# A change to a kernel

A Trainium2 kernel in raw Bass. Each change is traced through the code before it is run; then its result is given, and at the end why.

## The inputs

The reference program's inputs, by name, type and shape:

~~~text
L0_attn_a_up_x: float32 [8, 256, 128]
L0_attn_a_W_up: float32 [128, 256]
L0_attn_a_b_up: float32 [256]
L0_attn_a_conv_w: float32 [128, 3]
L0_attn_a_conv_b: float32 [128]
L0_attn_a_W_delta: float32 [128, 128]
L0_attn_a_b_delta: float32 [128]
L0_attn_a_W_B: float32 [128, 64]
L0_attn_a_b_B: float32 [64]
L0_attn_a_W_C: float32 [128, 64]
L0_attn_a_b_C: float32 [64]
L0_attn_a_A_log: float32 [128, 64]
L0_attn_a_D_skip: float32 [128]
L0_attn_a_W_down: float32 [128, 128]
L0_attn_a_b_down: float32 [128]
L0_attn_b_Wq: float32 [128, 128]
L0_attn_b_Wk: float32 [128, 128]
L0_attn_b_Wv: float32 [128, 128]
L0_attn_b_Wo: float32 [128, 128]
L0_attn_b_bo: float32 [128]
L0_ffn_Wqkv: float32 [6, 128, 3072]
L0_ffn_q_scale: float32 [6, 64]
L0_ffn_k_scale: float32 [6, 64]
L0_ffn_Wo: float32 [6, 1024, 128]
L0_ffn_ln_g: float32 [6, 128]
L0_ffn_ln_b: float32 [6, 128]
L0_ffn_W1: float32 [6, 128, 682]
L0_ffn_b1: float32 [6, 682]
L0_ffn_W2: float32 [6, 341, 128]
L0_ffn_b2: float32 [6, 128]
L1_attn_a_beta: float32 [16]
L1_attn_a_Wq: float32 [128, 128]
L1_attn_a_bq: float32 [128]
L1_attn_a_Wk: float32 [128, 128]
L1_attn_a_bk: float32 [128]
L1_attn_a_Wv: float32 [128, 128]
L1_attn_a_bv: float32 [128]
L1_attn_a_Wo: float32 [128, 128]
L1_attn_a_bo: float32 [128]
L1_attn_b_Wq: float32 [128, 128]
L1_attn_b_Wk: float32 [128, 128]
L1_attn_b_Wv: float32 [128, 128]
L1_attn_b_Wo: float32 [128, 128]
L1_attn_b_bo: float32 [128]
L1_ffn_w_gate: float32 [352, 128]
L1_ffn_w_up: float32 [352, 128]
L1_ffn_w_down: float32 [128, 352]
~~~

## The kernel

This version passes the check below. Parts that the changes do not touch are left out, as marked.

~~~python
from contextlib import ExitStack
import numpy as np
import concourse.bass as bass
from concourse import mybir
F32 = mybir.dt.float32
BF16 = mybir.dt.bfloat16
U32 = mybir.dt.uint32
ACT = mybir.ActivationFunctionType
ALU = mybir.AluOpType
AX = mybir.AxisListType
P = 128
B, L, C = 8, 256, 128
# ... lines 13 to 15 left out
LN_EPS = 1e-5
def view(ap, dims, off=0):
    return bass.AP(ap.tensor, ap.offset + off, [list(ap.ap[0])] + [list(d) for d in dims])
def need(eng, sem, value):
    if isinstance(value, int) and value <= 0:
        return
    eng.wait_ge(sem, value)
# ... lines 23 to 30 left out
    def sb(self, name, shape, dt=F32):
        return self.ctx.enter_context(self.nc.sbuf_tensor(f"{self.tag}_{name}", shape, dt))
# ... lines 33 to 36 left out
class Net:
    def __init__(self, nc, dram, out, root):
# ... lines 39 to 41 left out
        self.ident = root.sb("ident", [P, P])
# ... lines 43 to 46 left out
        self.minus_half = root.sb("minus_half", [P, P // 2])
# ... lines 48 to 61 left out
def load_stream(net):
    nc = net.nc
    with Mem(nc, "load") as m:
# ... lines 65 to 72 left out
        def _(pool):
            nc.gpsimd.memset(net.ident[:, :], 0.0).then_inc(const_ok, 1)
            nc.gpsimd.memset(net.mean[:, :], 1.0 / C)
            nc.gpsimd.memset(net.ones[:, :], 1.0)
            nc.gpsimd.memset(net.minus_half[:, :], -0.5)
            pool.wait_ge(const_ok, 1)
            nc.gpsimd.affine_select(out=net.ident[:, :], in_=net.ident[:, :], compare_op=ALU.not_equal, fill=1.0,
                                    base=0, pattern=[[-1, P]], channel_multiplier=1).then_inc(ident_ok, 1)
        @block.tensor
        def _(pe):
            pe.wait_ge(ident_ok, 1)
            pe.wait_ge(x_in, 16)
            for t in range(TT):
                ins = nc.tensor.transpose(ptr[t // 4][:, t % 4 * P:(t % 4 + 1) * P], xtok[:, t, :], net.ident[:, :])
# ... lines 87 to 89 left out
        def _(act):
            act.wait_ge(ident_ok, 1)
            nc.scalar.activation(net.identb[:, :], net.ident[:, :], ACT.Copy)
        @block.vector
        def _(dve):
            dve.wait_ge(ident_ok, 1)
            nc.vector.tensor_scalar(net.center[:, :], net.ident[:, :], 1.0 / C, None, ALU.subtract)
            for j in range(BANK // P):
                nc.vector.tensor_reduce(net.pick[:, j, :], view(net.ident[:, :], [[0, P], [P * P // BANK, BANK // P]], j), AX.X, ALU.add)
# ... lines 99 to 101 left out
def store_stream(net):
    nc = net.nc
    with Mem(nc, "store") as m:
# ... lines 105 to 110 left out
        def _(pe):
            for t in range(TT):
                ins = nc.tensor.transpose(ptr[t // 4][:, t % 4 * P:(t % 4 + 1) * P],
                                          net.xT[:, t // 2, t % 2 * P:(t % 2 + 1) * P], net.ident[:, :])
# ... lines 115 to 119 left out
                dve.wait_ge(turned, q + 1)
                nc.vector.tensor_copy(xtok[:, 4 * q:4 * q + 4, :].rearrange("p t c -> p (t c)"), ptr[q][:, :]).then_inc(copied, 1)
        @block.sync
        def _(sp):
            for q in range(4):
# ... lines 125 to 131 stand in the diff
def normalise(net, tag, prefetch, beside_pool=None, beside_dve=None):
    nc = net.nc
    with Mem(nc, f"{tag}_ln") as m:
        NT = BANK // P
        NC = T // BANK
        GAP = P // NC
        sq = m.sb("sq", [P, T])
        var = m.sb("var", [P, NC, NT])
# ... lines 140 to 144 left out
        cleared, centred, squared, summed, with_eps, rooted, turned, copied, spread = (
            net.sem(f"{tag}_ln_{n}") for n in ("cleared", "centred", "squared", "summed", "with_eps", "rooted", "turned", "copied", "spread"))
        x = net.xT[:, :, :].rearrange("p b l -> p (b l)")
        z = net.zT[:, :, :].rearrange("p b l -> p (b l)")
        part = lambda t, q: t[:, q * BANK:(q + 1) * BANK]
# ... lines 150 to 155 left out
        def _(pool):
# ... lines 157 to 163 left out
            nc.gpsimd.tensor_tensor(by_tile(root[:, :]), var[:, :, :], view(net.minus_half[:, 0:1], [[NT, NC], [1, NT]]), ALU.pow).then_inc(rooted, 1)
        @block.tensor
        def _(pe):
            def centre(q):
                nc.tensor.matmul(p_cen[:, q, :], net.center[:, :], part(x, q), start=True, stop=True).then_inc(centred, 1)
# ... lines 169 to 183 left out
            nc.tensor.transpose(p_rootT, root[:, :], net.ident[:, :]).then_inc(turned, 1)
            pe.wait_ge(copied, 1)
            for pair in ((0, 1), (2, 3)):
# ... lines 187 to 190 left out
                ins.then_inc(spread, 1)
        @block.scalar
        def _(act):
            for q in range(NC):
                act.wait_ge(centred, q + 1)
                nc.scalar.activation(part(sq, q), p_cen[:, q, :], ACT.Square).then_inc(squared, 1)
            for q in range(NC):
                nc.scalar.activation(part(z, q), p_cen[:, q, :], ACT.Copy)
            act.wait_ge(turned, 1)
            nc.scalar.activation(rootT[:, :], p_rootT, ACT.Copy).then_inc(copied, 1)
        @block.vector
        def _(dve):
# ... lines 203 to 205 left out
            nc.vector.tensor_scalar(var[:, :, :], by_tile(p_var), LN_EPS, None, ALU.add).then_inc(with_eps, 1)
            dve.wait_ge(copied, 1)
            for q in range(NC):
                dve.wait_ge(spread, q // 2 + 1)
                nc.vector.tensor_tensor(part(z, q), part(z, q), p_bc[:, q, :], ALU.mult)
    net.release_past()
def softplus_exp(nc, act, s, t, chunks):
    part = lambda n, c: t[n][:, c * BANK:(c + 1) * BANK]
    for c in chunks:
        act.wait_ge(s["mag_ready"], c + 1)
        nc.scalar.activation(part("ex", c), part("mag", c), ACT.Exp, scale=-1.0).then_inc(s["ex_ready"], 1)
def softplus_ln(nc, act, s, t, chunks):
    part = lambda n, c: t[n][:, c * BANK:(c + 1) * BANK]
# ... lines 219 to 222 left out
    part = lambda n, c: t[n][:, c * BANK:(c + 1) * BANK]
# ... lines 224 to 240 left out
def mamba(net, tag):
    nc, d = net.nc, net.d
    p_ = "L0_attn_a_"
    with Mem(nc, tag) as m:
# ... lines 245 to 271 left out
        with Mem(nc, f"{tag}_in") as mi:
# ... lines 273 to 326 left out
            def _(act):
# ... lines 328 to 346 left out
                def cast(k, q):
# ... lines 348 to 351 left out
                    nc.scalar.activation(part(low[k], q), part(rest[k], q), ACT.Copy).then_inc(s[f"low{k}"], 1)
# ... lines 353 to 451 left out
        with Mem(nc, f"{tag}_scan") as ms:
# ... lines 453 to 482 left out
            def wait_product(eng, g):
                if g >= 0 and on_pool(g):
                    eng.wait_ge(s["hc_pool"], pool_count(g))
                elif g >= 0:
# ... lines 487 to 492 left out
            def _(pe):
                def spread_b(g):
# ... lines 495 to 498 left out
                    nc.tensor.matmul(p_b[g % 2][:, :], view(pick[:, n % 32:n % 32 + 1], [[0, P]]), parts[0][:, n // 32, q * BANK:(q + 1) * BANK],
                                     start=True, stop=True).then_inc(s["b_spread"], 1)
                def spread_c(g):
# ... lines 502 to 508 left out
                    nc.tensor.matmul(p_c[g % 2][:, :], view(pick[:, n % 32:n % 32 + 1], [[0, P]]), parts[1][:, n // 32, q * BANK:(q + 1) * BANK],
                                     start=True, stop=True).then_inc(s["c_spread"], 1)
                def add_y(g):
                    half, c = divmod(g, ALL)
# ... lines 513 to 515 left out
                    nc.tensor.matmul(p_y[g % CH][:, :], net.ident[:, :], hc[:, g % RING, :], start=c < CH, stop=c >= ALL - CH,
# ... lines 517 to 532 left out
            def _(act):
                act.wait_ge(s["first_ok"], 1)
                tail = lambda t, q: chunk(t, q).rearrange("p (b l) -> p b l", b=SEQ_Q)[:, :, 1:]
                def copy_b(g):
# ... lines 537 to 540 left out
                    nc.scalar.activation(b_all[:, g % AHEAD, :], p_b[g % 2][:, :], ACT.Copy).then_inc(s["b_ready"], 1)
                def decays(g):
# ... lines 543 to 545 left out
                    nc.scalar.activation(decay[g % 2][:, :].rearrange("p (b l) -> p b l", b=SEQ_Q)[:, :, 1:], tail(delta, columns(g)), ACT.Exp,
                                         scale=a_neg[:, state(g):state(g) + 1]).then_inc(s["decayed"], 1)
                def copy_c(g):
                    act.wait_ge(s["c_spread"], g + 1)
                    need(act, s["hc_pool"], pool_count(g) - 2)
                    nc.scalar.activation(c_all[:, pool_count(g) % 2, :], p_c[g % 2][:, :], ACT.Copy).then_inc(s["c_ready"], 1)
# ... lines 552 to 623 left out
QB = 64
KW = QB + WIN
PAIRS = HEADS // 2
COUPLES = 4
NU = 2 * COUPLES
# ... lines 629 to 635 stand in the diff
PAIRS_OF_BANKS = [("qk", 2, 2), ("probs", 3, 2), ("qk", 2, 3), ("probs", 3, 3), ("probs", 2, 0), ("score", 2, 1),
         ("score", 2, 2), ("score", 2, 3), ("qk", 1, 0), ("qk", 1, 1), ("probs", 2, 1), ("score", 1, 0)]
PROJECTIONS = [("v_ready", 2, 0), ("v_ready", 2, 1), ("rotated", 1, 4), ("v_ready", 2, 2), ("rotated", 1, 5), ("rotated", 1, 6),
               ("rotated", 1, 7), ("v_ready", 2, 3), ("rotated", 0, 0), ("rotated", 0, 1), ("rotated", 0, 2), ("rotated", 0, 3)]
QK_COUPLES = QK_UNITS // 2
# ... lines 641 to 644 left out
def local_transformer(net, tag):
    nc, d = net.nc, net.d
    with Mem(nc, tag) as m:
# ... lines 648 to 687 left out
            load_w2(sp, 0)
        rope = m.sb("rope", [P, DEPTH, 2, 4, DH])
        mask = m.sb("mask", [P, 2, KW])
        xs = m.sb("xs", [P, 2, L])
        kT = m.sb("kT", [P, 2, PAIRS, WIN + L])
# ... lines 693 to 699 stand in the diff
                own = qkscale[:, k, which, :]
                nc.gpsimd.tensor_tensor(rope[:, k, :, 2 * which, :], rope0[:, :, 2 * which, :],
                                        view(own, [[0, 2], [1, DH]]), ALU.mult)
                nc.gpsimd.tensor_tensor(rope[:, k, :, 2 * which + 1, :].rearrange("p t (a c) -> p t a c", a=2),
                                        rope0[:, :, 2 * which + 1, :].rearrange("p t (a c) -> p t a c", a=2),
                                        view(own, [[0, 2], [-DH // 2, 2], [1, DH // 2]], DH // 2),
# ... lines 706 to 718 left out
                                    base=-WIN, pattern=[[1, KW]], channel_multiplier=0).then_inc(s["consts"], 1)
            pool.wait_ge(s["const_in"], 16 * 3)
            for k in range(EARLY_ROPES):
                scaled_rope(k)
        def prepare_margins(dve):
# ... lines 724 to 730 stand in the diff
        normalise(net, tag, prefetch, prepare_masks, prepare_margins)
        sq = m.sb("sq", [P, 2, BANK])
        ss = m.sb("ss", [P, 2, 2 * 2 * HEADS])
        ssc = m.sb("ssc", [P, 2 * 2 * HEADS])
        rinv = m.sb("rinv", [P, 2 * 2 * HEADS])
# ... lines 736 to 745 left out
        var = m.sb("var", [P, 2])
        diag = m.sb("diag", [P, 2, P])
        xn = m.sb("xn", [P, L])
        g = m.sb("g", [P, 3, L])
        pj = [m.ps(f"pj{i}", [P, BANK]) for i in range(2)]
        fb = m.ps("fb", [P, BANK])
        tb = [[m.ps(f"tb{i}{j}", [P, BANK]) for j in range(2)] for i in range(2)]
# ... lines 753 to 759 stand in the diff
        def heads8(ap):
            return ap.rearrange("p (h c) -> p h c", c=DH)
        def pipeline(eng, iteration, at_start=lambda n: None):
            def runner(n, par):
                def run(step, lag, k):
                    if 0 <= n - lag < SEQS:
                        step(n - lag, (par + lag) % 2, k)
# ... lines 767 to 770 left out
        def before(ring, step, seq, banks):
            at = next(i for i, e in enumerate(ring) if (e[0], e[2]) == step)
# ... lines 773 to 785 left out
        def _(sp):
# ... lines 787 to 792 left out
            def move_v(b, par, _):
                sp.wait_ge(s["v_ready"], V_UNITS * b + V_UNITS)
                need(sp, s["pv_ready"], COUPLES * (b - 1))
                for place, row, source, source_row in ((3, QB, 0, 0), (2, 0, 0, QB), (2, QB, 1, 0)):
                    sp.dma_start(v[row:row + QB, par, place, :, :], v[source_row:source_row + QB, par, source, :, :]).then_inc(s[f"v_moved{b % 2}"], 16)
            def next_wo(e, par, _):
                if e % B == B - 1 and e // B + 1 < DEPTH:
                    sp.wait_ge(s["wo_ready"], e + 1)
# ... lines 801 to 824 left out
        def _(pool):
# ... lines 826 to 828 left out
            def scale(a, par, u):
                pool.wait_ge(s["root_steps"], ROOT_ALL * a + ROOT_ALL)
                pool.wait_ge(s["summed"], QK_UNITS * a + u + 1)
                r = view(rinv[:, u * 8:(u + 1) * 8], [[1, 8], [0, DH]])
                nc.gpsimd.tensor_tensor(heads8(qk[:, u, :]), heads8(qk[:, u, :]), r, ALU.mult).then_inc(s["scaled"], 1)
            def root(a, par, step):
                if step == 0:
                    pool.wait_ge(s["summed_sq"], QK_UNITS * a + QK_UNITS)
                    need(pool, s["scaled"], QK_UNITS * a)
                    nc.gpsimd.tensor_scalar(ssc[:, :], ss[:, par, :], 1e-24, None, ALU.max).then_inc(s["root_steps"], 1)
# ... lines 839 to 844 stand in the diff
                nc.gpsimd.tensor_tensor(at, at, view(rsum[:, k // 2, k % 2, 0:1], [[1, 4], [0, KW]]), ALU.mult).then_inc(s["weighted"], 1)
            def iteration(run):
                run(add_parts, 0, 0)
                run(norm_p, 2, 3)
                run(add_parts, 0, 1)
                run(scale, 1, 4)
                run(scale, 1, 5)
                run(add_parts, 0, 2)
# ... lines 853 to 858 stand in the diff
                run(norm_p, 2, 7)
                run(add_parts, 0, 4)
                run(norm_p, 1, 0)
                run(norm_p, 1, 1)
                run(add_parts, 0, 5)
# ... lines 864 to 866 left out
                run(scale, 0, 0)
                run(scale, 0, 1)
                run(add_parts, 0, 7)
                run(norm_p, 1, 2)
                run(scale, 0, 2)
                run(scale, 0, 3)
# ... lines 873 to 878 left out
        def _(pe):
# ... lines 880 to 921 left out
            def turn_probs(c, par, kk):
                banks = free_pair("probs", c, kk)
                pe.wait_ge(s["weighted"], NU * c + 2 * kk + 2)
                for h in range(2):
                    for i in range(4):
                        for low in range(2):
                            rows, at = slice(low * QB, (low + 1) * QB), (4 * h + i) * QB
                            ins = nc.tensor.transpose(banks[low][:, at:at + QB], pr[rows, (NU * c + 2 * kk + h) % PR_RING, i, :], net.ident[rows, rows])
                ins.then_inc(s["probs_turned"], 1)
            def weigh(c, par, kk):
# ... lines 932 to 935 left out
                need(pe, s["o_copied"], COUPLES * c + kk)
# ... lines 937 to 942 left out
                ins.then_inc(s["pv_ready"], 1)
            def turn_qk(b, par, j):
                banks = free_pair("qk", b, j)
                pe.wait_ge(s["scaled"], QK_UNITS * b + 2 * j + 2)
                for half in range(2):
                    for i in range(4):
                        for low in range(2):
                            rows, at = slice(low * QB, (low + 1) * QB), (4 * half + i) * QB
                            ins = nc.tensor.transpose(banks[low][:, at:at + QB], qk[rows, 2 * j + half, i * P:(i + 1) * P], net.ident[rows, rows])
                ins.then_inc(s["qk_turned"], 1)
            def out_project(e, par, part):
                pe.wait_ge(s["o_copied"], COUPLES * e + 3 + part)
# ... lines 955 to 957 left out
                for j in range(4 * part, 4 * part + 4):
                    ins = nc.tensor.matmul(fb[:, 0:L], wo[:, j, :], oT[:, j, :], start=(j == 0), stop=(j == INNER // P - 1))
                if part == 1:
                    ins.then_inc(s["wo_ready"], 1)
            def centre(e, par, _):
                pe.wait_ge(s["xs2_ready"], 2 * e + 2)
                pe.wait_ge(s["z1_ready"], e + 1)
                nc.tensor.matmul(fb[:, 0:L], net.center[:, :], xs2[:, :], start=True, stop=True).then_inc(s["centred"], 1)
            def variance(e, par, _):
                pe.wait_ge(s["squared2"], e + 1)
                for t in range(2):
                    ins = nc.tensor.matmul(fb[:, L + t:L + t + 1], sq2[:, t * P:(t + 1) * P], net.mean[:, :], start=True, stop=True)
                ins.then_inc(s["var_ready"], 1)
            def spread(e, par, _):
                pe.wait_ge(s["diag_ready"], e + 1)
                for t in range(2):
                    ins = nc.tensor.matmul(fb[:, t * P:(t + 1) * P], net.ones[:, :], diag[:, t, :], start=True, stop=True)
                ins.then_inc(s["spread"], 1)
            def up(e, par, part):
# ... lines 977 to 983 left out
                for i, (half, j) in enumerate((((1, 0), (1, 1)), ((1, 2), (0, 0)), ((0, 1), (0, 2)))[part]):
                    ins = nc.tensor.matmul(fb[0:FT[j], i * L:(i + 1) * L], w1[:, half * DIN + j * P:half * DIN + j * P + FT[j]], xn[:, :],
                                           start=True, stop=True)
                ins.then_inc(s["up_ready"], 1)
            def down(f, par, _):
                pe.wait_ge(s["g_ready"], 3 * f + 3)
                pe.wait_ge(s["w2_in"], 32 * (f // B) + 32)
                for j in range(3):
                    ins = nc.tensor.matmul(fb[:, 0:L], w2[0:FT[j], j, :], g[0:FT[j], j, :], start=(j == 0), stop=(j == 2))
                ins.then_inc(s["down_ready"], 1)
            def iteration(run):
# ... lines 995 to 1003 left out
                run(spread, 4, 0)
# ... lines 1005 to 1034 left out
        def _(act):
# ... lines 1036 to 1039 left out
            def copy_v(b, par, j):
                act.wait_ge(s["v_projected"], V_UNITS * b + j + 1)
                if j == 0:
                    need(act, s["pv_ready"], COUPLES * (b - 1))
                    if b == 0:
                        act.wait_ge(s["pad_ok"], 1)
                nc.scalar.activation(v[:, par, j // 2, j % 2 * 8:(j % 2 + 1) * 8, :], heads8(projection_bank("v_ready", j)[:, :]),
                                     ACT.Copy).then_inc(s["v_ready"], 1)
            def exps(c, par, k):
                act.wait_ge(s["maxed"], NU * c + k + 1)
                need(act, s["probs_turned"], (NU * c + k - PR_RING) // 2 + 1)
                need(act, s["sum_inv"], COUPLES * (c - 1) + k // 2 + 1)
                scores = pair_of_banks("score", k // 2)[k % 2]
                for i in range(4):
                    ins = nc.scalar.activation(pr[:, (NU * c + k) % PR_RING, i, WIN:WIN + KW], scores[:, i * KW:(i + 1) * KW], ACT.Exp,
                                               scale=-1.0, bias=nmax[:, k, i:i + 1], accum_out=esum[:, k // 2, k % 2, i:i + 1])
                ins.then_inc(s["exped"], 1)
            def copy_probs(c, par, j):
                kk, low = j // 2, j % 2
                act.wait_ge(s["probs_turned"], COUPLES * c + kk + 1)
                need(act, s["pv_ready"], COUPLES * c + kk + 1 - PT_RING)
                nc.scalar.activation(prT[:, kk % PT_RING, low, :], pair_of_banks("probs", kk)[low][:, :], ACT.Copy).then_inc(s["probs_copied"], 1)
            def copy_qk(b, par, i):
# ... lines 1063 to 1067 left out
                first = t * P + which * WIN + low * QB
                nc.scalar.activation((qT, kT)[which][:, par, :, first:first + QB],
                                     pair_of_banks("qk", j)[low][:, :].rearrange("p (a t) -> p a t", t=QB), ACT.Copy).then_inc(s["qk_copied"], 1)
            def square2(e, par, _):
                act.wait_ge(s["centred"], e + 1)
# ... lines 1073 to 1082 stand in the diff
                    act.wait_ge(s["cols_in"], 16 * 9)
                act.wait_ge(s["xn0_ready"], e + 1)
                need(act, s["up_ready"], 3 * e)
                nc.scalar.activation(xn[:, :], fb[:, L:2 * L], ACT.Identity, bias=cols[:, e // B, 8:9]).then_inc(s["xn_ready"], 1)
            def gelu(e, par, j):
# ... lines 1088 to 1092 left out
                nc.scalar.activation(g[0:FT[j], j, :], fb[0:FT[j], j % 2 * L:(j % 2 + 1) * L], ACT.Gelu,
# ... lines 1094 to 1139 left out
        def _(dve):
            z = net.zT
            def shift_in(n, par, _):
# ... lines 1143 to 1146 left out
                for own, to, count in ((slice(0, h), 0, L), (slice(h, C), 1, L - 1)):
                    nc.vector.tensor_reduce(xs[own, par, to:to + count], z[own, n % B, 0:count].rearrange("p (t o) -> p t o", o=1),
                                            AX.X, ALU.add).then_inc(s["xs_ready"], 1)
            def rotate(a, par, u):
# ... lines 1151 to 1157 left out
                cosines = view(tabs, [[0, 8], [1, DH]])
                sines = view(tabs, [[0, 8], [DH // 2, 2], [1, DH // 2]], DH)
                nc.vector.tensor_tensor(heads8(qk[:, u, :]), heads8(bank[:, :]), cosines, ALU.mult)
                swapped = view(bank[:, :], [[DH, 8], [-DH // 2, 2], [1, DH // 2]], DH // 2)
# ... lines 1162 to 1164 left out
            def sum_squares(a, par, u):
# ... lines 1166 to 1168 left out
                nc.vector.tensor_reduce(ss[:, par, 8 * u:8 * u + 8], heads8(sq[:, u % 2, :]), AX.X, ALU.add).then_inc(s["summed_sq"], 1)
# ... lines 1170 to 1178 left out
            def recip(c, par, kk):
                dve.wait_ge(s["exped"], NU * c + 2 * kk + 2)
                need(dve, s["weighted"], NU * (c - 1) + 2 * kk + 2)
                nc.vector.reciprocal(rsum[:, kk, :, :], esum[:, kk, :, :]).then_inc(s["sum_inv"], 1)
            def copy_o(c, par, kk):
                t, half = couple(kk)
                dve.wait_ge(s["pv_ready"], COUPLES * c + kk + 1)
                if kk == 0:
                    need(dve, s["wo_ready"], c)
                    if c == 0:
                        dve.wait_ge(s["rope_ok"], 2 * DEPTH)
                nc.vector.tensor_copy(oT[:, 4 * half:4 * half + 4, t * P:(t + 1) * P],
                                      ob[:, :].rearrange("p (i t) -> p i t", i=4)).then_inc(s["o_copied"], 1)
            def residual1(e, par, _):
                h = C // 2
                dve.wait_ge(s["wo_ready"], e + 1)
                need(dve, s["centred"], e)
                for own, to, count in ((slice(0, h), 0, L), (slice(h, C), 1, L - 1)):
                    nc.vector.tensor_tensor(xs2[own, to:to + count], z[own, e % B, 0:count], fb[own, 0:count], ALU.add).then_inc(s["xs2_ready"], 1)
                need(dve, s["z_ready"], B + e - 1)
# ... lines 1199 to 1224 stand in the diff
                dve.wait_ge(s["spread"], e + 1)
                nc.vector.scalar_tensor_tensor(fb[:, L:2 * L], fb[:, 0:L], cols[:, e // B, 7:8], cen[:, :], ALU.mult, ALU.mult).then_inc(s["xn0_ready"], 1)
            def gate(e, par, j):
                dve.wait_ge(s["gelu_ready"], 3 * e + 3)
                dve.wait_ge(s["up_ready"], 3 * e + (2 if j == 0 else 3))
                at = L if j != 1 else 0
                nc.vector.scalar_tensor_tensor(g[0:FT[j], j, :], fb[0:FT[j], at:at + L], cols[0:FT[j], e // B, j:j + 1], g[0:FT[j], j, :],
                                               ALU.add, ALU.mult).then_inc(s["g_ready"], 1)
            def residual2(f, par, _):
                dve.wait_ge(s["down_ready"], f + 1)
                dve.wait_ge(s["z1_ready"], f + 1)
                nc.vector.scalar_tensor_tensor(z[:, f % B, :], fb[:, 0:L], cols[:, f // B, 6:7], z1[:, f % 2, :],
# ... lines 1237 to 1240 left out
            def iteration(run):
# ... lines 1242 to 1248 left out
                run(sum_squares, 1, 2)
                run(rotate, 1, 2)
                run(recip, 3, 3)
                run(rotate, 1, 3)
                run(maxima, 2, 0)
# ... lines 1254 to 1270 stand in the diff
                run(affine, 4, 0)
                run(sum_squares, 1, 4)
                run(rotate, 1, 5)
                run(sum_squares, 1, 5)
# ... lines 1275 to 1296 left out
def turn_weights(nc, pe, w_in, bank, ident, sem):
    for i in range(w_in.shape[1]):
        ins = nc.tensor.transpose(bank[:, i * C:(i + 1) * C], w_in[:, i, :], ident[:, :])
    ins.then_inc(sem, 1)
def dense_attention(net, tag):
# ... lines 1302 to 1306 left out
    with Mem(nc, tag) as m:
# ... lines 1308 to 1335 left out
        def _(pe):
            pe.wait_ge(w_in_ok, 16 * 4)
            turn_weights(nc, pe, w_in, bank[7], net.ident, s["w_turned"])
            pe.wait_ge(s["w_ready"], 1)
            def project(t):
                need(pe, s["qkv_ready"], t - 3)
                need(pe, s["prod_dve"], t - 3)
                tokens = view(net.zT[:, 0, 0:1], [[SLO, P]], t)
                nc.tensor.matmul(bank[t % 4][:, 0:3 * C], tokens, wT[:, 0:3, :].rearrange("p i c -> p (i c)"),
                                 start=True, stop=True).then_inc(s["projected"], 1)
            def sum_products(t):
# ... lines 1347 to 1349 left out
                for c in range(HD):
                    ins = nc.tensor.matmul(e[t % 2][:, 0:EE], net.ident[:, :], pq[:, t % 2, c, :, :].rearrange("p a b -> p (a b)"),
# ... lines 1352 to 1361 left out
            for a in range(NH):
                ins = nc.tensor.transpose(bank[a // 4][:, a % 4 * P:(a % 4 + 1) * P], o_all[:, a, :, :].rearrange("p s c -> p (s c)"), net.ident[:, :])
# ... lines 1364 to 1371 left out
        def _(act):
            act.wait_ge(s["w_turned"], 1)
            nc.scalar.activation(wT[:, :, :].rearrange("p i c -> p (i c)"), bank[7][:, :], ACT.Copy).then_inc(s["w_ready"], 1)
            def copy(t):
                act.wait_ge(s["projected"], t + 1)
                need(act, s["prod_dve"], t - 3)
                nc.scalar.activation(qkv[:, t, :], bank[t % 4][:, 0:3 * C], ACT.Copy).then_inc(s["qkv_ready"], 1)
            def exps(t):
# ... lines 1380 to 1382 left out
                nc.scalar.activation(pr[:, t % 2, :], sh[:, t % 2, :], ACT.Exp, scale=float(HD) ** -0.5).then_inc(s["exped"], 1)
# ... lines 1384 to 1389 left out
            for q in range(4):
                act.wait_ge(s["turned"], q + 1)
                nc.scalar.activation(yT[:, :, 4 * q:4 * q + 4, :], view(bank[q][:, 0:1], [[SHI, B], [P, 4], [1, SHI]]), ACT.Copy).then_inc(s["yT_ready"], 1)
        def products(eng, t, a0, a1, keys):
            na = a1 - a0
            q = view(qkv[:, t, 0:1], [[1, HD], [HD, na], [0, NH]], a0 * HD)
            k = view(keys, [[1, HD], [0, na], [HD, NH]], C)
            return eng.tensor_tensor(pq[:, t % 2, :, a0:a1, :], q, k, ALU.mult)
        @block.gpsimd
        def _(pool):
# ... lines 1400 to 1403 left out
            def weigh(t):
                pool.wait_ge(s["exped"], t + 1)
                need(pool, s["u_ready"], t - 1)
                p = view(pr[:, t % 2, 0:1], [[NH, NH], [0, HD], [1, NH]])
                v = view(qkv[:, t, 0:1], [[0, NH], [1, HD], [HD, NH]], 2 * C)
                nc.gpsimd.tensor_tensor(view(pv[:, t % 2, 0:1], [[PR // NH, NH], [NH, HD], [1, NH]]), p, v, ALU.mult).then_inc(s["weighed"], 1)
# ... lines 1410 to 1416 left out
        def _(dve):
# ... lines 1418 to 1422 left out
            def maxima(t):
# ... lines 1424 to 1426 left out
                nc.vector.tensor_reduce(mx[:, t % 2, :], rows, AX.X, ALU.max).then_inc(s["maxed"], 1)
                dve.wait_ge(s["maxed"], t + 1)
                need(dve, s["exped"], t - 1)
                nc.vector.tensor_tensor(sh[:, t % 2, :].rearrange("p (a b) -> p a b", a=NH), rows, view(mx[:, t % 2, 0:1], [[1, NH], [0, NH]]),
                                        ALU.subtract).then_inc(s["shifted"], 1)
            def sum_probs(t):
                dve.wait_ge(s["exped"], t + 1)
                nc.vector.tensor_reduce(sums[:, t % 2, :], pr[:, t % 2, :].rearrange("p (a b) -> p a b", a=NH), AX.X, ALU.add).then_inc(s["psummed"], 1)
# ... lines 1435 to 1438 left out
            def sum_values(t):
                dve.wait_ge(s["weighed"], t + 1)
                need(dve, s["o_ready"], t - 1)
                nc.vector.tensor_reduce(o[:, t % 2 * P:(t % 2 + 1) * P], pv[:, t % 2, :].rearrange("p (o b) -> p o b", b=NH), AX.X, ALU.add).then_inc(s["u_ready"], 1)
            def divide(t):
                dve.wait_ge(s["inverted"], t + 1)
                dve.wait_ge(s["u_ready"], t + 1)
                nc.vector.tensor_tensor(o_all[:, :, t, :], o[:, t % 2 * P:(t % 2 + 1) * P].rearrange("p (a c) -> p a c", c=HD),
                                        view(inv[:, t % 2, 0:1], [[1, NH], [0, HD]]), ALU.mult).then_inc(s["o_ready"], 1)
# ... lines 1448 to 1465 left out
def linear_attention(net, tag):
# ... lines 1467 to 1469 left out
    UNITS_L = [(s, r, min(2, s + 1 - r)) for s in STEPS for r in range(0, s + 1, 2)]
    LAST = {s: max(u for u, unit in enumerate(UNITS_L) if unit[0] == s) for s in range(B)}
    NCH = 2 * NQ
    with Mem(nc, tag) as m:
# ... lines 1474 to 1489 left out
        scale = m.sb("scale", [P, 1])
# ... lines 1491 to 1502 left out
        names = ("w_turned w_ready heads_ok blocks_ok grown scaled shrunk projected v_ready mag_ready ex_ready w1_ready err_ready lnw_ready "
                 "tail_ready sp_ready summed_k qks_ready prod_ready spread av_ready num_ready den_up den_ready o_ready out_ready pre_ready").split()
        s = {n: net.sem(f"{tag}_{n}") for n in names}
        flat = lambda t: t.rearrange("p b l -> p (b l)")
        part = lambda t, c: t[:, c * BANK:(c + 1) * BANK]
# ... lines 1508 to 1510 left out
        def _(pe):
            z = flat(net.zT[:, :, :])
            pe.wait_ge(w_in_ok, 16 * 4)
            turn_weights(nc, pe, w_in, bank[7], net.ident, s["w_turned"])
# ... lines 1515 to 1519 left out
            def spread(u):
# ... lines 1521 to 1523 left out
                nc.tensor.matmul(bank[4 + u % 2][:, 0:nr * L], blocks[:, :], prod[:, u % 2, 0:nr, :].rearrange("p r l -> p (r l)"),
                                 start=True, stop=True).then_inc(s["spread"], 1)
            def add_up(u):
                step, r0, nr = UNITS_L[u]
                pe.wait_ge(s["av_ready"], u + 1)
                if r0 == 0:
                    need(pe, s["o_ready"], B - 2 - step)
# ... lines 1531 to 1557 left out
        def _(act):
# ... lines 1559 to 1561 left out
            nc.scalar.activation(wT[:, :, :].rearrange("p i c -> p (i c)"), bank[7][:, :], ACT.Copy).then_inc(s["w_ready"], 1)
            def argument(c):
                act.wait_ge(s["projected"], c + 1)
                nc.scalar.activation(part(sp_["pre"], c), bank[c % 8][:, :], ACT.Identity, bias=shrunk_bias[:, c // NQ:c // NQ + 1],
                                     scale=shrink[:, :]).then_inc(s["pre_ready"], 1)
# ... lines 1567 to 1595 left out
        def _(dve):
            nc.vector.tensor_reduce(of_head[:, :], net.ident[:, :].rearrange("p (a c) -> p a c", c=HD), AX.X, ALU.add).then_inc(s["heads_ok"], 1)
            dve.wait_ge(s["heads_ok"], 1)
            nc.vector.tensor_copy(blocks[:, :].rearrange("p (a c) -> p a c", c=HD), view(of_head[:, 0:1], [[1, NH], [0, HD]])).then_inc(s["blocks_ok"], 1)
            dve.wait_ge(s["grown"], 1)
            nc.vector.tensor_scalar(scale[:, :], grow[:, :], float(HD) ** 0.5, None, ALU.mult).then_inc(s["scaled"], 1)
            dve.wait_ge(s["scaled"], 1)
            nc.vector.reciprocal(shrink[:, :], scale[:, :]).then_inc(s["shrunk"], 1)
# ... lines 1604 to 1608 left out
            def weigh(u):
                step, r0, nr = UNITS_L[u]
                dve.wait_ge(s["spread"], u + 1)
# ... lines 1612 to 1618 left out
            def divide(step):
                dve.wait_ge(s["num_ready"], LAST[step] + 1)
                dve.wait_ge(s["den_ready"], NQ - step // 2)
                nc.vector.tensor_tensor(o[:, step, :], bank[6 + step % 2][:, 0:L], rden[:, step, :], ALU.mult).then_inc(s["o_ready"], 1)
# ... lines 1623 to 1647 left out
def fp4_sems(net, tag, name):
    return {n: net.sem(f"{tag}_{name}_{n}") for n in ("am", "scale", "inv0", "inv", "a", "expo", "magic", "moved", "q", "out")}
# ... lines 1650 to 1653 left out
def fp4_max(nc, t, s, src):
    nc.vector.tensor_reduce(t["am"][:, :], in_blocks(src), AX.X, ALU.max, apply_absolute_value=True).then_inc(s["am"], 1)
def fp4_scale(nc, dve, t, s, count, src, free):
    need(dve, s["out"], free)
    dve.wait_ge(s["am"], count)
    nc.vector.tensor_scalar(t["scale"][:, :], t["am"][:, :], 1.0 / 6.0, 1e-12, ALU.mult, ALU.max).then_inc(s["scale"], 1)
    dve.wait_ge(s["scale"], count)
    nc.vector.reciprocal(t["inv0"][:, :], t["scale"][:, :]).then_inc(s["inv0"], 1)
# ... lines 1662 to 1666 left out
    nc.vector.tensor_scalar(t["expo"][:, :].bitcast(U32), t["a"][:, :].bitcast(U32), EXPONENT, None, ALU.bitwise_and).then_inc(s["expo"], 1)
# ... lines 1668 to 1674 left out
def fp4_times_scale(eng, ops, t, s, count, out):
    eng.wait_ge(s["q"], count)
    ops.tensor_tensor(in_blocks(out), in_blocks(t["q"][:, :]), per_block(t["scale"][:, :]), ALU.mult).then_inc(s["out"], 1)
# ... lines 1678 to 1721 left out
def fp4_ffn(net, tag):
# ... lines 1723 to 1729 left out
    with Mem(nc, tag) as m:
# ... lines 1731 to 1736 left out
        x_ = {n: m.sb(f"x_{n}", [P, w]) for n, w in (("scale", NX), ("inv", NX), ("a", L), ("magic", L), ("moved", L), ("q", L))}
# ... lines 1738 to 1748 left out
        sx = {n: net.sem(f"{tag}_x_{n}") for n in ("am", "scale", "inv0", "inv", "a", "turned_a", "expo", "magic", "moved", "q", "out")}
        sh = {n: net.sem(f"{tag}_h_{n}") for n in ("am", "scale", "inv0", "inv", "a", "expo", "magic", "moved", "q", "out")}
# ... lines 1751 to 1806 left out
        def _(act):
            def copy_x(n):
                act.wait_ge(s["xq_turned"], n + 1)
                need(act, s["up_ready"], 2 * (n - 1))
                nc.scalar.activation(xqT[:, n % 2, :], x_back, ACT.Copy).then_inc(s["xqT_ready"], 1)
# ... lines 1812 to 1815 left out
            def copy_h(r):
# ... lines 1817 to 1819 left out
                nc.scalar.activation(hqT[0:DF_TILES[2], 2, :], h_last[0:DF_TILES[2], :], ACT.Copy).then_inc(s["hqT_ready"], 1)
            def add(r):
                act.wait_ge(s["out_ready"], r + 1)
                nc.scalar.activation(net.xT[:, r, :], p_out, ACT.Copy).then_inc(s["added"], 1)
# ... lines 1824 to 1843 left out
        def _(dve):
            def round_x(n):
                done = n + 1
                dve.wait_ge(s["z_turned"], done)
                nc.vector.tensor_reduce(x_am, in_blocks(x_in), AX.X, ALU.max, apply_absolute_value=True).then_inc(sx["am"], 1)
                need(dve, sx["out"], n)
                dve.wait_ge(sx["am"], done)
                nc.vector.tensor_scalar(x_["scale"][:, :], x_am, 1.0 / 6.0, 1e-12, ALU.mult, ALU.max).then_inc(sx["scale"], 1)
                dve.wait_ge(sx["scale"], done)
                nc.vector.reciprocal(x_inv0, x_["scale"][:, :]).then_inc(sx["inv0"], 1)
# ... lines 1854 to 1860 left out
                nc.vector.tensor_scalar(x_expo.bitcast(U32), x_in.bitcast(U32), EXPONENT, None, ALU.bitwise_and).then_inc(sx["expo"], 1)
                dve.wait_ge(sx["expo"], done)
                nc.vector.tensor_scalar(x_["magic"][:, :], x_expo, 1.0, MAGIC, ALU.max, ALU.mult).then_inc(sx["magic"], 1)
            def multiply(p):
# ... lines 1865 to 1869 left out
                nc.vector.tensor_reduce(h_am, in_blocks(h[:, :]), AX.X, ALU.max, apply_absolute_value=True).then_inc(sh["am"], 1)
# ... lines 1871 to 1874 left out
            def scale_h(p):
# ... lines 1876 to 1878 left out
                nc.vector.tensor_scalar(h_scale, h_am, 1.0 / 6.0, 1e-12, ALU.mult, ALU.max).then_inc(sh["scale"], 1)
                dve.wait_ge(sh["scale"], done)
# ... lines 1881 to 1886 left out
                nc.vector.tensor_scalar(h_["expo"][:, :].bitcast(U32), h_["a"][:, :].bitcast(U32), EXPONENT, None, ALU.bitwise_and).then_inc(sh["expo"], 1)
# ... lines 1888 to 1899 left out
def head_attention(net, tag):
# ... lines 1901 to 1903 left out
    with Mem(nc, tag) as m:
# ... lines 1905 to 1938 left out
        def _(pe):
# ... lines 1940 to 1983 left out
            ins.then_inc(s["spread"], 1)
# ... lines 1985 to 1995 left out
        def _(act):
            for n in range(B):
                act.wait_ge(s["qk_up"], n + 1)
                nc.scalar.activation(qk[:, 2 * n:2 * n + 2, :].rearrange("p t c -> p (t c)"), bank[n % 4][:, :], ACT.Copy).then_inc(s["qk_ready"], 1)
            for g in range(4):
                act.wait_ge(s["v_turned"], g + 1)
                nc.scalar.activation(vT[:, :, 4 * g:4 * g + 4, :], view(bank[g][:, 0:1], [[SHI, B], [P, 4], [1, SHI]]), ACT.Copy).then_inc(s["vT_ready"], 1)
            act.wait_ge(s["shifted"], 1)
            nc.scalar.activation(ex[:, :, :], sh[:, :, :], ACT.Exp, scale=float(HD) ** -0.5).then_inc(s["exped"], 1)
            for g in range(4):
                act.wait_ge(s["y_up"], g + 1)
                nc.scalar.activation(y[:, 2 * g:2 * g + 2, :, :].rearrange("p n h c -> p (n h c)"), bank[g][:, :], ACT.Copy).then_inc(s["y_ready"], 1)
                if g == 1:
                    act.wait_ge(s["att_turned"], 1)
                    nc.scalar.activation(attT[:, :, :].rearrange(bab), bank[7][0:NH, 0:P], ACT.Copy).then_inc(s["attT_ready"], 1)
        @block.vector
        def _(dve):
            nc.vector.tensor_reduce(of_head[:, :], net.ident[:, :].rearrange("p (a c) -> p a c", c=HD), AX.X, ALU.add).then_inc(s["masks_ok"], 1)
            nc.vector.tensor_reduce(of_chan[:, :], view(net.ident[:, 0:1], [[1, HD], [HD, NH]]), AX.X, ALU.add).then_inc(s["masks_ok"], 1)
            nc.vector.tensor_reduce(of_row[:, :], view(net.ident[:, 0:1], [[1, SHI], [SHI, HALF]]), AX.X, ALU.add).then_inc(s["masks_ok"], 1)
            nc.vector.tensor_copy(to_rows[:, :].rearrange("p (b s) -> p b s", s=SHI), view(net.ident[0:NH, 0:1], [[1, NH], [0, SHI]])).then_inc(s["masks_ok"], 1)
            for g in range(4):
                dve.wait_ge(s["v_up"], g + 1)
                nc.vector.tensor_copy(v_all[:, :, 4 * g:4 * g + 4, :], view(bank[4 + g][:, 0:1], [[HD, NH], [C, 4], [1, HD]])).then_inc(s["v_ready"], 1)
            dve.wait_ge(s["masks_ok"], 4)
            for g in range(2):
                dve.wait_ge(s["prod_ready"], g + 1)
                nc.vector.tensor_tensor(same_d[:, 4 * g:4 * g + 4, :, :].rearrange("p n b c -> p (n b) c"), bank[4 + g][:, :].rearrange("p (e c) -> p e c", c=HD),
                                        view(of_chan[:, 0:1], [[0, 4 * NH], [1, HD]]), ALU.mult).then_inc(s["same_ready"], 1)
                dve.wait_ge(s["same_ready"], g + 1)
                nc.vector.tensor_reduce(part_e[:, 4 * g:4 * g + 4, :], same_d[:, 4 * g:4 * g + 4, :, :], AX.X, ALU.add).then_inc(s["part_ready"], 1)
# ... lines 2027 to 2029 left out
            nc.vector.tensor_reduce(mx[:, :], energy, AX.X, ALU.max).then_inc(s["maxed"], 1)
# ... lines 2031 to 2033 left out
            nc.vector.tensor_reduce(sums[:, :], ex[:, :, :], AX.X, ALU.add).then_inc(s["summed"], 1)
# ... lines 2035 to 2038 left out
            dve.wait_ge(s["spread"], 1)
            for half in range(2):
                nc.vector.tensor_tensor(mix[:, half, :, :, :].rearrange("p n a s -> p (n a) s"), view(bank[6][:, 0:1], [[1, B * NH], [0, SHI]], P + half * P),
                                        view(of_row[:, 0:1], [[0, B * NH], [1, SHI]]), ALU.mult).then_inc(s["mix_ready"], 1)
# ... lines 2043 to 2050 left out
        net = Net(nc, dram, out, root)
        load_stream(net)
        run = {"mamba": mamba, "local0": local_transformer, "dense_attn": dense_attention, "local1": local_transformer,
               "linear_attn": linear_attention, "fp4_0": fp4_ffn, "head_attn": head_attention, "fp4_1": fp4_ffn}
# ... lines 2055 to 2058 left out
def shape_constants():
# ... lines 2060 to 2067 left out
    scale = np.power(base[None, :], power[:, None]).astype(f32)
# ... lines 2069 to 2089 left out
~~~

## The check

Each version is built for the chip and then run in the instruction-level simulator with its race detector on. The run must end, and the outputs must be finite and agree with the reference within bounds. A version can fail by a data race, a semaphore race, a deadlock, NaN or inf, wrong values, a read of memory that it has not written, or a refusal by the build. The simulator fills memory that was never written with NaN and refuses most reads of bytes that still belong to an earlier tile.

## Change 1, to the kernel above

~~~diff
--- before.py
+++ after.py
@@ -125,7 +125,6 @@
                 sp.wait_ge(copied, q + 1)
                 sp.dma_start(out_v[:, 4 * q:4 * q + 4, :], xtok[:, 4 * q:4 * q + 4, :]).then_inc(stored, 16)
             sp.wait_ge(stored, 64)
-SEED = float(0x5F3759DF)
 def warm(nc, net, bank, count):
     for _ in range(count):
         nc.tensor.matmul(bank, net.identb[:, :], view(net.identb[:, :], [[0, BANK // P], [1, P]]), start=True, stop=True)
@@ -629,7 +628,6 @@
 PR_RING = 6
 PT_RING = 2
 ROOT_ALL = 2
-STD_STEPS = 1 + 3 * 3
 V_BLOCK = (3, 0, 2, 1)
 SEQS = DEPTH * B
 TAIL = 6
@@ -693,7 +691,7 @@
         v = m.sb("v", [P, 2, 4, HEADS, DH])
         pr = m.sb("pr", [P, PR_RING, 4, P])
         xs2 = m.sb("xs2", [P, L])
-        newton = m.sb("newton", [P, 2, 2, 7])
+        deviation = m.sb("deviation", [P, 2])
         EARLY_ROPES = 3
         def scaled_rope(k):
             for which in range(2):
@@ -724,7 +722,6 @@
             for i in range(2):
                 nc.vector.memset(xs[C // 2:C, i, 0:1], 0.0)
             nc.vector.memset(xs2[C // 2:C, 0:1], 0.0)
-            nc.vector.memset(newton[:, :, :, 6], 1.5)
             nc.vector.memset(v[0:QB, :, 3, :, :], 0.0)
             nc.vector.memset(kT[:, :, :, 0:WIN], 0.0)
             nc.vector.memset(pr[:, :, :, 0:WIN], 0.0).then_inc(s["pad_ok"], 1)
@@ -753,7 +750,7 @@
         ob = m.ps("ob", [P, BANK])
         names = ("xs_ready projected squared summed_sq rotated summed v_projected v_ready v_moved0 v_moved1 "
                  "root_steps scaled var_in probs_turned probs_copied qk_turned qk_copied scored maxed exped weighted "
-                 "pv_ready sum_inv o_copied wo_ready z1_ready xs2_ready centred squared2 var_ready std_steps diag_ready spread "
+                 "pv_ready sum_inv o_copied wo_ready z1_ready xs2_ready centred squared2 var_ready std_ready diag_ready spread "
                  "xn0_ready xn_ready up_ready gelu_ready g_ready down_ready z_ready").split()
         s.update({n: net.sem(f"{tag}_{n}") for n in names})
         block = m.block()
@@ -839,6 +836,10 @@
                 else:
                     pool.wait_ge(s["root_steps"], ROOT_ALL * a + step)
                     nc.gpsimd.tensor_tensor(rinv[:, :], ssc[:, :], net.minus_half[:, :], ALU.pow).then_inc(s["root_steps"], 1)
+            def std(e, par, _):
+                pool.wait_ge(s["var_in"], e + 1)
+                need(pool, s["diag_ready"], e)
+                nc.gpsimd.tensor_tensor(deviation[:, :], var[:, :], net.minus_half[:, 0:2], ALU.pow).then_inc(s["std_ready"], 1)
             def norm_p(c, par, k):
                 pool.wait_ge(s["sum_inv"], COUPLES * c + k // 2 + 1)
                 at = pr[:, (NU * c + k) % PR_RING, :, WIN:WIN + KW]
@@ -853,6 +854,7 @@
                 run(norm_p, 2, 4)
                 run(norm_p, 2, 5)
                 run(add_parts, 0, 3)
+                run(std, 4, 0)
                 run(scale, 1, 6)
                 run(scale, 1, 7)
                 run(norm_p, 2, 6)
@@ -1073,10 +1075,10 @@
                 nc.scalar.activation(sq2[:, :], fb[:, 0:L], ACT.Square)
                 nc.scalar.activation(cen[:, :], fb[:, 0:L], ACT.Copy).then_inc(s["squared2"], 1)
             def spread_std(e, par, _):
-                act.wait_ge(s["std_steps"], STD_STEPS * e + STD_STEPS)
+                act.wait_ge(s["std_ready"], e + 1)
                 need(act, s["spread"], e)
                 for t in range(2):
-                    ins = nc.scalar.activation(diag[:, t, :], net.ident[:, :], ACT.Copy, scale=newton[:, 1, t, 1:2])
+                    ins = nc.scalar.activation(diag[:, t, :], net.ident[:, :], ACT.Copy, scale=deviation[:, t:t + 1])
                 ins.then_inc(s["diag_ready"], 1)
             def bias_xn(e, par, _):
                 if e == 0:
@@ -1199,26 +1201,8 @@
                 nc.vector.tensor_tensor(z1[:, e % 2, :], z[:, e % B, :], fb[:, 0:L], ALU.add).then_inc(s["z1_ready"], 1)
             def add_eps(e, par, _):
                 dve.wait_ge(s["var_ready"], e + 1)
-                need(dve, s["diag_ready"], e)
-                nc.vector.tensor_scalar(var[:, :], fb[:, L:L + 2], LN_EPS, None, ALU.add)
-                nc.vector.tensor_scalar(newton[:, :, :, 3], view(fb[:, L:L + 2], [[0, 2], [1, 2]]), LN_EPS, -0.5,
-                                        ALU.add, ALU.mult).then_inc(s["var_in"], 1)
-            def std(e, par, step):
-                i, part = divmod(step - 1, 3)
-                old, new = newton[:, i % 2, :, :], newton[:, (i + 1) % 2, :, 1:3]
-                if step == 0:
-                    dve.wait_ge(s["var_in"], e + 1)
-                    ins = nc.vector.tensor_scalar(newton[:, 0, :, 1:3].bitcast(U32), view(var[:, :], [[1, 2], [0, 2]]).bitcast(U32), -0.5, SEED,
-                                                  ALU.mult, ALU.add)
-                else:
-                    dve.wait_ge(s["std_steps"], STD_STEPS * e + step)
-                    if part == 0:
-                        ins = nc.vector.tensor_reduce(old[:, :, 5], old[:, :, 1:4], AX.X, ALU.mult)
-                    elif part == 1:
-                        ins = nc.vector.tensor_reduce(old[:, :, 0], old[:, :, 5:7], AX.X, ALU.add)
-                    else:
-                        ins = nc.vector.tensor_reduce(new, view(old[:, 0, 0:2], [[7, 2], [0, 2], [1, 2]]), AX.X, ALU.mult)
-                ins.then_inc(s["std_steps"], 1)
+                need(dve, s["std_ready"], e)
+                nc.vector.tensor_scalar(var[:, :], fb[:, L:L + 2], LN_EPS, None, ALU.add).then_inc(s["var_in"], 1)
             def affine(e, par, _):
                 if e == 0:
                     dve.wait_ge(s["cols_in"], 16 * 9)
@@ -1254,17 +1238,7 @@
                 run(maxima, 2, 1)
                 run(copy_o, 3, 0)
                 run(add_eps, 4, 0)
-                run(std, 4, 0)
-                run(std, 4, 1)
-                run(std, 4, 2)
-                run(std, 4, 3)
-                run(std, 4, 4)
-                run(std, 4, 5)
-                run(std, 4, 6)
-                run(std, 4, 7)
-                run(std, 4, 8)
                 run(recip, 2, 0)
-                run(std, 4, 9)
                 run(rotate, 1, 4)
                 run(sum_squares, 1, 3)
                 run(copy_o, 3, 1)
~~~

### Trace

1. The hunks, in order.
 - `SEED` is removed, a module constant.
 - `STD_STEPS` is removed, a module constant.
 - `newton` [P,2,2,7] (28 floats, 112 bytes per partition) becomes `deviation` [P,2] (8 bytes).
 - The memset of `newton[..., 6]` to 1.5 is removed from `prepare_margins`.
 - Semaphore name `std_steps` becomes `std_ready`.
 - Pool gains `std(e)`: it reads `var` and `net.minus_half[:, 0:2]`, writes `deviation`, waits `var_in` and `diag_ready`, and increments `std_ready`.
 - Pool's iteration gains `run(std, 4, 0)` between `run(add_parts, 0, 3)` and `run(scale, 1, 6)`.
 - ACT's `spread_std` waits `std_ready` at e+1 and scales by `deviation[:, t:t+1]`.
 - DVE's `add_eps` drops its second output, waits `std_ready` at e instead of `diag_ready`, and raises `var_in` from the write of `var`; the DVE `std` is removed.
 - DVE's iteration loses ten `run(std, 4, ...)` lines.

2. Removed names. `SEED`, `STD_STEPS`, `newton` and `std_steps` have no remaining use in the printed lines. The removed memset was not the last of its run: `pr[:, :, :, 0:WIN]` still carries `pad_ok`. SBUF use falls. Nothing is left dangling here.

3. Legality of the new Pool instruction. `tensor_tensor(deviation, var, minus_half[:, 0:2], ALU.pow)` has three SBUF operands of shape [P,2], so the Trainium skill's page on PSUM, which bars GpSimd from PSUM, is respected. `minus_half` is [P, 64], and columns 0:2 are inside it. `memset(net.minus_half[:, :], -0.5)` fills it in the load stream. Two values, (var + eps) to the power -0.5, are what the Newton steps approximated. Legal, and the right value.

4. Are `var` and `deviation` reused safely?
 - `var`: add_eps(e) writes it after `need(dve, s["std_ready"], e)`, so std(e-1) has finished reading. std(e) reads after `var_in` >= e+1, raised by that write itself.
 - `deviation`: std(e) writes after `diag_ready` >= e, so spread_std(e-1) has finished. spread_std(e) reads after `std_ready` >= e+1.
 - Example e=0: no initial waits, `var_in` goes to 1, `std_ready` to 1, `diag_ready` to 1. Example e=5: `add_eps` needs 5, std needs `var_in` 6 and `diag_ready` 5.
 No access is left unordered.

5. `fb` after the removal. add_eps reads `fb[:, L:L+2]` in one instruction, and `var_in` is on it. PE's `spread` writes the same bank only after `diag_ready` >= e+1, which follows `std_ready`, which follows `var_in`. The chain closes any bank conflict there.

6. The new dependency crosses engines: DVE add_eps(e), Pool std(e), ACT spread_std(e), PE spread(e), DVE affine(e). The last link is `dve.wait_ge(s["spread"], e + 1)` in `affine`. So DVE now waits in affine(e) for Pool to reach std(e). Question: does Pool need, before std(e), anything that DVE issues only after affine(e)?

7. Pool's order. With `run(step, lag, k)` calling the step for n - lag, iteration n holds, before `run(std, 4, 0)`: `run(norm_p, 2, 3)`, `run(norm_p, 2, 4)`, `run(norm_p, 2, 5)`. For e = n-4 these are norm_p of c = e+2, k = 3, 4, 5. Each begins with `pool.wait_ge(s["sum_inv"], COUPLES * c + k // 2 + 1)`.
 For e=0 (n=4, c=2, COUPLES=4):
 - k=3 needs `sum_inv` >= 8+1+1 = 10.
 - k=4 and k=5 need >= 8+2+1 = 11.
 Already at the end of iteration 3, `run(norm_p, 1, 2)` is c=2, k=2, which needs 10 too. Pool takes its stream in order, so std(0) cannot be issued before `sum_inv` is 11.

8. DVE's order. `sum_inv` is incremented in `recip`, by one per call: `nc.vector.reciprocal(rsum[:, kk, :, :], ...).then_inc(s["sum_inv"], 1)`. The new iteration reads `recip 3,3`, `rotate 1,3`, `maxima 2,0`, `maxima 2,1`, `copy_o 3,0`, `add_eps 4,0`, `recip 2,0`, `rotate 1,4`, `sum_squares 1,3`, `copy_o 3,1`, `affine 4,0`. The numbering shows no hidden line between `copy_o 3,1` (1270) and `affine 4,0` (1271).
 At n=4, before affine(0), the recips that can have run are all four of c=0, all four of c=1 (the last is `recip 3,3` at n=4), and kk=0 of c=2. The total is 9.

9. Could lines 1242 to 1248, left out at the head of the iteration, hold kk=1 or kk=2 of c=2? recip(2, kk=1) waits `exped` >= 8*2+2+2 = 20, and `exps` waits `maxed` >= NU*c+k+1, up to 20 for c=2, k=3. The first maxima of c=2, `run(maxima, 2, 0)`, come later in the same DVE iteration. A recip of c=2 at the head would wait on a DVE instruction behind it, in the passing kernel as well. So those lines cannot supply it, and 9 stands as the ceiling.

10. Running it on from there.
 - Iterations 0 to 3: `0 <= n - 4` is false, so std, add_eps and affine are skipped and nothing is closed.
 - Iteration 4: DVE passes add_eps(0) with `need(dve, std_ready, 0)` skipped, sets `var_in` to 1, runs recip(2,0), bringing `sum_inv` to 9, then stands in affine(0) waiting for `spread` >= 1.
 - PE's `spread` waits `diag_ready` >= 1. ACT's `spread_std` waits `std_ready` >= 1. Pool must issue std(0), but stands in norm_p(c=2, k=2) waiting for `sum_inv` >= 10.
 - The tenth increment is recip(2, kk=1), behind affine(0) on DVE.
 The cycle is closed. It needs only n=4, which exists because SEQS = DEPTH*B with B = 8 gives at least 8 sequences.

11. Why the old order ran: the ten Newton steps stood on DVE itself before `affine`, so affine depended on no Pool progress in that chain. Pool could lag by most of an iteration on the softmax weights. The new step was put where it inherits that lag.

12. Could something break the cycle? No printed line other than `recip` increments `sum_inv`, and `std_ready` comes only from Pool's `std`. The semaphore waits are ordinary instructions in each engine's stream, so none is overtaken. Timing does not enter: the counts 9 against 10 hold on every schedule.

13. Weighing. Operands, values and buffer reuse are sound by steps 3 to 5. The certain fault is the circular wait of steps 7 to 10, met the first time std and affine are live, in the first local transformer. No race or wrong value comes before it. The forecast is a deadlock.

Verdict before the run: it deadlocks (chance of passing: 4 in 100).

### Result

The version deadlocked.

~~~text
DeadlockException: Deadlock detected!
simulate(): machine quiescent with 26 timeline(s) still parked — deadlock:
  core 0 I-10742: parked on SemWait { wait: SyncWait { sync_type: semaphore, id: 205, ant_name: Some("local0_diag_ready"), wait_mode: sem_ge_imm, wait_value: Some(1), wait_reg: None }, receive_overhead_ns: 29 }
  core 0 I-27241: parked on SemWait { wait: SyncWait { sync_type: semaphore, id: 204, ant_name: Some("local0_std_ready"), wait_mode: sem_ge_imm, wait_value: Some(1), wait_reg: None }, receive_overhead_ns: 8 }
  core 0 I-34330: parked on SemWait { wait: SyncWait { sync_type: semaphore, id: 206, ant_name: Some("local0_spread"), wait_mode: sem_ge_imm, wait_value: Some(1), wait_reg: None }, receive_overhead_ns: 7 }
[cut]
~~~

## Trying a fix

Steps 7 to 10 found it: `local0_std_ready`, `local0_diag_ready` and `local0_spread`, all waited at 1, are their chain. `run(std, 4, 0)` is the line at fault. The repair must issue std(e) before Pool needs a DVE step behind affine(e): lag 3, ahead of `add_parts` 4. The message is cut.

~~~diff
--- before.py
+++ after.py
@@ -855,9 +855,9 @@
                 run(norm_p, 2, 5)
                 run(add_parts, 0, 3)
-                run(std, 4, 0)
                 run(scale, 1, 6)
                 run(scale, 1, 7)
                 run(norm_p, 2, 6)
                 run(norm_p, 2, 7)
+                run(std, 3, 0)
                 run(add_parts, 0, 4)
                 run(norm_p, 1, 0)
~~~

Pool now issues std(0) in its iteration 3, after norm_p(1, 7), which needs `sum_inv` 8 from `recip 3,3`, ahead of `add_eps` on DVE. `norm_p` 1,0 already needs `recip 2,0`, behind `add_eps`, so from `norm_p` 1,0 on the wait for `var_in` closes no cycle. Counts and buffers are unchanged. The left-out `add_parts` probably waits for rotations up to 3, also ahead. The remaining risk is an ordering that only the removed DVE waits supplied; it weighs modestly. Chance of passing: 84 in 100.

The patched version passed the check.

The run confirms that the deadlock is gone and that no check fails; the patched version was not run on a chip. The patch cures the fault and keeps the whole change. Pool's `add_parts` 4 and `norm_p` 1,0 now stand behind the wait for `add_eps`. Directly after `run(norm_p, 1, 1)` would likely serve too. The forecast's word on `add_parts` guesses at its left-out waits.

## Why change 1 failed

The rule comes from the code: Pool's iteration n is paired with DVE's n+1, so lag 4 on DVE must be lag 3 on Pool.

Pool also stops earlier than the trace says. In its iteration 3, `run(scale, 0, 0)` is scale(3, 0) and needs `root_steps` >= 2*3 + 2 = 8. Root's step 0 for a = 3 needs every `summed_sq` of sequence 3, yet `run(sum_squares, 1, 4)` and `run(sum_squares, 1, 5)` stand after `run(affine, 4, 0)` in DVE's iteration 4.

A chip would hang as well (not run): the Trainium skill's page on debugging hangs lists unsatisfiable semaphore waits as a cause.

The trace in hindsight. The forecast was right. Steps 6 to 10 decided it, by the ring from DVE's `affine` through Pool's std(0).

Steps 7 and 10 are incomplete on Pool's place. Step 10's "stands in norm_p(c=2, k=2)" is false: `run(scale, 0, 0)` precedes `run(norm_p, 1, 2)`. Pool stops at scale(3, 0) at the latest; it may stop earlier, at root(3, 0), whose run line is left out, or at add_parts(3, 5), whose waits are left out and whose rotate(3, 5) stands behind `affine`. The ring stays the same.

That recip(2, 1) follows `affine` was inferred from counts, as its run line is left out. The first result settles the deadlock and three links; Pool's wait is cut. The pass of the patched version bears out that Pool's place for std was the fault.

To carry over. When a step moves to another engine of a software pipeline, place its lag by that engine's own offset: list every wait ahead of it in that stream, and check that none needs, directly or through other engines, an instruction behind the consumer of its result. Check also that the step's own waits need nothing that stands behind the step in its new stream.
